# A change to a kernel

A Trainium2 kernel in raw Bass. Each change is traced through the code before it is run; then its result is given, and at the end why.

## The inputs

From the reference program:

~~~python
kernel_name = 'mk_decoder_preln_d1_seqx_r2_07b9dd'
~~~

The reference program's inputs, by name, type and shape:

~~~text
x: float32 [2, 2048, 512]
ctx_1024: float32 [2, 154, 512]
L0_attn_w_qkv: float32 [512, 1536]
L0_attn_proj_matrix: float32 [16, 32, 128]
L0_attn_w_out: float32 [512, 512]
L0_attn_b_out: float32 [512]
L0_xattn_Wq: float32 [512, 512]
L0_xattn_bq: float32 [512]
L0_xattn_Wk: float32 [512, 512]
L0_xattn_bk: float32 [512]
L0_xattn_Wv: float32 [512, 512]
L0_xattn_bv: float32 [512]
L0_xattn_Wo: float32 [512, 512]
L0_xattn_bo: float32 [512]
L0_ffn_router_w: float32 [512, 8]
L0_ffn_w_gate: float32 [8, 512, 256]
L0_ffn_w_up: float32 [8, 512, 256]
L0_ffn_w_down: float32 [8, 256, 512]
L0_ffn_ws_gate: float32 [512, 512]
L0_ffn_ws_up: float32 [512, 512]
L0_ffn_ws_down: float32 [512, 512]
~~~

## The kernel

This version passes the check below. Parts that the changes do not touch are left out, as marked.

~~~python
import itertools
from contextlib import ExitStack
import concourse.bass as bass
import numpy as np
from concourse import mybir
F32 = mybir.dt.float32
F32R = mybir.dt.float32r
BF16 = mybir.dt.bfloat16
ALU = mybir.AluOpType
ACT = mybir.ActivationFunctionType
AX = mybir.AxisListType
P = 128
HI, LO = 0, 1
PASSES = ((HI, HI), (HI, LO), (LO, HI))
D = 512
C = D // P
H = 16
HD = D // H
HG = P // HD
G = H // HG
F = 128
TB = 512
TT = TB // P
KEYS = 154
KREM = KEYS - P
KPAD = 32
CTXW = P + KPAD + P
# ... lines 28 to 30 left out
UNITS = E + 2
# ... lines 32 to 35 left out
QSLOTS = 8
# ... lines 37 to 44 left out
def x3_part(x3_dram, n):
    per = C * TB // X3_PART
    return x3_dram[n // per][:, n % per * X3_PART:(n % per + 1) * X3_PART]
def constants():
    ident = np.eye(P, dtype=np.float32)
# ... lines 50 to 56 stand in the diff
            spread[32 * quad[p] + g, g, p] = 1
    pick = (np.arange(P)[:, None] % HD == np.arange(E)).astype(np.float32)
# ... lines 59 to 65 stand in the diff
def decoder_kernel(nc, a, out):
    NB = a["x"].shape[0]
    BLK = a["x"].shape[1] // TB
    NBLK = NB * BLK
    x_blk = a["x"].rearrange("b (k t p) d -> (b k) p t d", t=TT, p=P)
    out_bat = out.rearrange("b (n p) d -> b p n d", p=P)
# ... lines 72 to 78 stand in the diff
    with ExitStack() as whole:
        ident = whole.enter_context(nc.sbuf_tensor("ident", [P, P], F32))
        half = whole.enter_context(nc.sbuf_tensor("half", [P, TT], F32))
        bk = whole.enter_context(nc.sbuf_tensor("bk", [P, C], F32))
        stage = whole.enter_context(nc.sbuf_tensor("stage", [P, 3 * C * D], F32))
        q_out = [whole.enter_context(nc.semaphore(f"q_out{n}")) for n in range(2)]
        xq_out = [whole.enter_context(nc.semaphore(f"xq_out{n}")) for n in range(2)]
        x2_out = [whole.enter_context(nc.semaphore(f"x2_out{n}")) for n in range(2)]
        x3_out = whole.enter_context(nc.semaphore("x3_out"))
        first = First()
        first.bk = bk
        with ExitStack() as places:
            def place(name, shape, dt=F32):
                return places.enter_context(nc.sbuf_tensor("first_" + name, shape, dt))
            place("skipped", [P, 2 * FT * D * 2])
            with nc.sbuf_tensor("first_keys", [P, H * (P + KPAD)], F32), nc.sbuf_tensor("first_ctx", [P, C, CTXW], F32) as ctx:
# ... lines 95 to 100 left out
        for name in ("ctx_in", "x_in", "const_in", "sum_set", "w_hi", "w_lo", "t_set"):
            first.sems[name] = whole.enter_context(nc.semaphore("first_" + name))
        with ExitStack() as linear:
            kv_w = linear.enter_context(nc.sbuf_tensor("kv_w", [P, NB, H, HD], F32))
            ks_w = linear.enter_context(nc.sbuf_tensor("ks_w", [P, NB, H, HD], F32))
            f_w = linear.enter_context(nc.sbuf_tensor("f_w", [3 * HD, H, F], F32R))
            qk3 = linear.enter_context(nc.sbuf_tensor("qk3", [3 * HD, H, TB], F32R))
            q_in = [linear.enter_context(nc.semaphore(f"li_q_in{g}")) for g in range(G)]
            with nc.sbuf_tensor("w_kv", [P, 2, 2, C, D], F32R) as w_kv:
                pass
            qp = linear.enter_context(nc.sbuf_tensor("qp", [P, QSLOTS, TB], F32))
            with nc.sbuf_tensor("qp_rest", [P, H - QSLOTS, TB], F32) as qp_rest:
                pass
            wq = linear.enter_context(nc.sbuf_tensor("wq", [P, 2, C, D], F32R))
# ... lines 115 to 123 stand in the diff
    def __init__(self):
        self.sems = {}
def a_rows(stage, f, row, half):
    at = (2 * row + half) * 2 * P
    return unit_slot(stage, f)[:, at:at + 2 * P]
def load_group(sp, q_dram, b, g, q3, landed):
    cols = slice(g * HG * TB, (g + 1) * HG * TB)
    for r, part in enumerate((HI, LO, HI)):
        sp.dma_start(q3[r * HD:(r + 1) * HD].bitcast(F32).rearrange("p h t -> p (h t)")[:, cols],
                     q_dram[b, part][:, cols]).then_inc(landed, 16)
def project(nc, a, NBLK, BLK, x_blk, q_dram, ident, f_w, k3, q_in, q_out, kv_w, ks_w, w_kv, first_heads, half,
            stage):
    NB = NBLK // BLK
    STEPS = G * TT
# ... lines 138 to 180 left out
    for key in itertools.chain(*LAST_STEPS):
# ... lines 182 to 184 left out
    JOBS = [(0, "T", t) for t in range(TT)]
# ... lines 186 to 190 left out
    for key in JOBS:
# ... lines 192 to 194 left out
    with ExitStack() as ctx:
        def sb(name, shape, dt=F32):
            return ctx.enter_context(nc.sbuf_tensor("pr_" + name, shape, dt))
        def sem(name):
            return ctx.enter_context(nc.semaphore("pr_" + name))
# ... lines 200 to 217 left out
        f_in, next_in, const_in, const_set = sem("f_in"), sem("next_in"), sem("const_in"), sem("const_set")
        zero_set = sem("zero_set")
# ... lines 220 to 225 left out
        def bank_of(key):
            return pj[POS[key] % BANKS]
# ... lines 228 to 237 left out
        with nc.Block() as block:
# ... lines 239 to 405 left out
                def norm(m, t):
                    dve.wait_ge(rstd_set, m + 1)
                    nc.vector.tensor_scalar(x[:, t], x[:, t], mv[:, t, 0:1], rstd[:, t:t + 1],
                                            ALU.subtract, ALU.mult).then_inc(xn_set, 1)
# ... lines 410 to 510 left out
            def _(pe):
                def bank_free(key):
                    n = POS[key] - BANKS
                    if n >= 0 and JOBS[n][1] == "V":
                        pe.wait_ge(act_read, ACT_AT[JOBS[n]])
                    elif n >= 0:
                        pe.wait_ge(dve_read, DVE_AT[JOBS[n]])
                def piece(key, lo, hi):
# ... lines 519 to 523 left out
                    for n in range(lo, hi):
# ... lines 525 to 534 left out
                        else:
                            c, (s, m) = n // 3, PASSES[n % 3]
                            g = key[2]
                            cols = slice(g * P, (g + 1) * P)
# ... lines 539 to 578 left out
                def kv(i, n):
# ... lines 580 to 584 left out
                    first, last = i % BLK == 0 and n == 0, i % BLK == BLK - 1 and t == TT - 1
# ... lines 586 to 617 left out
                            head(HG * (g - 1) + t)
                for t in range(TT):
# ... lines 620 to 637 stand in the diff
        m = {"XQ": i - 1, "ND": i + 1 if job[1] < G - 1 else i}.get(job[0], i)
        return m if 0 <= m < NBLK else None
    JOBS = []
    for i in range(-1, NBLK + 1):
        for s in range(SLOTS):
            for job in PLAN[s]:
                m = block_of(i, job)
                if job[0] != "ND" and m is not None and (len(job) == 2 or job[2] == 0):
                    JOBS.append((m, *job[:2]))
    POS = {key: n for n, key in enumerate(JOBS)}
    with ExitStack() as ctx:
        def sb(name, shape, dt=F32):
            return ctx.enter_context(nc.sbuf_tensor("li_" + name, shape, dt))
        def sem(name):
            return ctx.enter_context(nc.semaphore("li_" + name))
        wo = sb("wo", [P, 2, C, D], F32R)
# ... lines 654 to 661 stand in the diff
        den = sb("den", [P, 2, TB])
        xq = sb("xq", [P, 2, 2, TB], F32R)
# ... lines 664 to 668 left out
        pause = sb("pause", [P, 1])
        h_bank = [ctx.enter_context(nc.psum_tensor(f"li_h_bank{n}", [P, 512], F32)) for n in range(HBANKS)]
# ... lines 671 to 692 stand in the diff
            engine.wait_ge(num_full, n // HG + 1 if n < QSLOTS else (n + H - QSLOTS) // HG + 1)
        def turns(slot):
# ... lines 695 to 697 left out
        with nc.Block() as block:
            @block.sync
            def _(sp):
                def load_q(b, g):
                    sp.wait_ge(h_full, H * (b - 2) + HG * (g + 1))
                    if b == NBLK - 1 and g == 0:
                        for landed in q_out:
                            sp.wait_ge(landed, 16 * Q_DMAS * NBLK)
                    load_group(sp, q_dram, b, g, q3, q_in[g])
                def query_out(m, g):
# ... lines 708 to 720 stand in the diff
                        sp.wait_ge(o_taken, TT * (i + 1))
                        sp.dma_start(x1_dram[i], x[:].rearrange("p t d -> p (t d)")).then_inc(x1_out, 16)
                    if now and s == 7 and i + 1 < NBLK:
                        sp.wait_ge(x1_out, 16 * (i + 1))
                        sp.wait_ge(xn_set, TT * (i + 1))
                        sp.dma_start(x[:], x_blk[i + 1]).then_inc(x_in, 16)
                    if i == NBLK - 1 and s == 0:
                        sp.wait_ge(h_full, H * (NBLK - 1))
# ... lines 729 to 731 left out
                    if i == 0 and s == 7:
                        sp.wait_ge(wo_lo, 1)
                        sp.wait_ge(wq_lo, 1)
                        for n, name in enumerate(("WkT", "WvT", "WoT")):
                            sp.dma_start(staged(stage, n), a[name].rearrange("(c p) n -> p c n", p=P)).then_inc(next_in, 16)
                turns(slot)
                sp.wait_ge(next_in, 48)
                sp.wait_ge(scaled, 1)
                sp.wait_ge(x1_out, 16 * NBLK)
            @block.gpsimd
# ... lines 742 to 762 stand in the diff
                        pool.wait_ge(norm_hi, G * i + g + 1)
                        nc.gpsimd.tensor_tensor(u_att[:, LO, g], num[:, g], u_att[:, HI, g].bitcast(F32), ALU.subtract)\
                            .then_inc(norm_lo, 1)
# ... lines 766 to 772 left out
            def _(act):
                def take_num(b, g):
                    act.wait_ge(num_full, G * b + g + 1)
                    if b:
                        act.wait_ge(norm_lo, G * (b - 1) + g + 1)
                    nc.scalar.copy(num[:, g], p_num[:]).then_inc(num_taken, 1)
# ... lines 779 to 797 stand in the diff
                        act.wait_ge(xq_full, G * i)
                    elif t == 0:
                        for out in q_out:
                            act.wait_ge(out, 16 * Q_DMAS * NBLK)
                    act.wait_ge(t_full, TT * i + t + 1)
                    nc.scalar.copy(u_ln[:, HI, :, t * P:(t + 1) * P],
# ... lines 804 to 810 stand in the diff
                    nc.scalar.activation(xq[:, g % 2, HI], bank_of(m, "XQ", g)[:], ACT.Identity, bias=bq[:, g:g + 1])\
                        .then_inc(xq_hi, 1)
                def slot(i, s, ahead, now, behind):
                    if i == -1 and s == 0:
                        nc.scalar.copy(wo[:, HI], staged(stage, 1)).then_inc(wo_hi, 1)
                    for h in range(PER * s, PER * (s + 1) if ahead else 0):
# ... lines 817 to 824 stand in the diff
                            .then_inc(bent_set, 1)
                        act.wait_ge(bent_set, n + 1)
                        nc.scalar.activation(qp[:, n % QSLOTS], qp[:, n % QSLOTS], ACT.Exp, scale=-1.0)\
                            .then_inc(exp_set, 1)
                    if i == 0 and s == 3:
                        act.wait_ge(num_full, G)
                        nc.scalar.copy(wq[:, HI], staged(stage, 2)).then_inc(wq_hi, 1)
                    if now and s == 0:
# ... lines 833 to 855 stand in the diff
                    if (ahead or i == -1) and s == 7:
                        take_num(i + 1, 2)
                    if now and s == 7:
                        turned(i, 2)
                        turned(i, 3)
                turns(slot)
            @block.vector
            def _(dve):
# ... lines 864 to 874 stand in the diff
                    dve.wait_ge(o_full, n + 1)
                    nc.vector.tensor_tensor(x[:, t], x[:, t], bank_of(i, "O", t)[:], ALU.add).then_inc(o_taken, 1)
                    dve.wait_ge(o_taken, n + 1)
                    nc.vector.bn_stats(stats[:, t], x[:, t]).then_inc(stats_set, 1)
                    dve.wait_ge(stats_set, n + 1)
                    nc.vector.tensor_copy(pause[:], half[:, 0:1])
                    nc.vector.bn_aggr(mv[:, t], stats[:, t]).then_inc(aggr_set, 1)
                    dve.wait_ge(aggr_set, 2 * n + 1)
                    nc.vector.tensor_scalar(mv[:, t, 1:2], mv[:, t, 1:2], EPS, None, ALU.add).then_inc(aggr_set, 1)
                def norm(i, t):
                    n = TT * i + t
                    dve.wait_ge(rstd_set, n + 1)
                    if n >= 2:
                        dve.wait_ge(t_full, n - 1)
                    nc.vector.tensor_scalar(xn[:, t % 2], x[:, t], mv[:, t, 0:1], rstd[:, t:t + 1],
                                            ALU.subtract, ALU.mult).then_inc(xn_set, 1)
                def turned(i, t):
                    part = slice(t * P, (t + 1) * P)
                    dve.wait_ge(turn_hi, TT * i + t + 1)
                    nc.vector.tensor_tensor(u_ln[:, LO, :, part], bank_of(i, "T", t)[:].rearrange("p (c n) -> p c n", c=C),
                                            u_ln[:, HI, :, part].bitcast(F32), ALU.subtract).then_inc(turn_lo, 1)
# ... lines 896 to 900 left out
                def query(m, g):
                    dve.wait_ge(xq_hi, G * m + g + 1)
                    nc.vector.scalar_tensor_tensor(xq[:, g % 2, LO], bank_of(m, "XQ", g)[:], bq[:, g:g + 1],
                                                   xq[:, g % 2, HI].bitcast(F32), ALU.add, ALU.subtract)\
                        .then_inc(xq_taken, 1)
                def slot(i, s, ahead, now, behind):
# ... lines 907 to 922 stand in the diff
                    if s == 3 and behind:
# ... lines 924 to 943 stand in the diff
                            .then_inc(wo_lo, 1)
                    if i == 2 and s == 3:
                        dve.wait_ge(next_in, 48)
                        nc.vector.tensor_scalar(staged(stage, 0), staged(stage, 0), float(HD) ** -0.5, None, ALU.mult)\
                            .then_inc(scaled, 1)
                    if i == 0 and s == 3:
# ... lines 950 to 961 stand in the diff
                def bank_free(key):
                    n = POS[key] - BANKS
                    if n >= 0:
                        m, kind, index = JOBS[n]
                        pe.wait_ge(TAKEN[kind], 4 * m + index + 1)
                def head(b, h):
                    n = H * (b - 1) + h
                    if h % HG == 0:
                        pe.wait_ge(q_in[h // HG], 48 * (b + 1))
# ... lines 971 to 973 left out
                def attend_group(b, g):
# ... lines 975 to 980 left out
                    for j in range(HG):
                        mm = nc.tensor.matmul(p_den[j * HD:(j + 1) * HD, :], ks_w[:, b // BLK, HG * g + j], slot_of(j),
# ... lines 983 to 985 left out
                        pe.wait_ge(num_taken, n)
                    for j in range(HG):
# ... lines 988 to 1001 stand in the diff
                    if i == 0 and t == 0 and lo == 0:
                        pe.wait_ge(wo_lo, 1)
                    for n in range(lo, hi):
                        g, (s, m) = n // 3, PASSES[n % 3]
                        if t == 0 and n % 3 == 0:
                            pe.wait_ge(norm_lo, G * i + g + 1)
                        mm = nc.tensor.matmul(bank_of(i, "O", t)[:], u_att[:, s, g, t * P:(t + 1) * P], wo[:, m, g],
# ... lines 1009 to 1015 left out
                        mm = nc.tensor.transpose(bank_of(i, "T", t)[:, c * P:(c + 1) * P], xn[:, t % 2, c * P:(c + 1) * P],
                                                 ident[:])
                    mm.then_inc(t_full, 1)
                def queries(i, g, lo, hi):
# ... lines 1020 to 1027 left out
                        mm = nc.tensor.matmul(bank_of(i, "XQ", g)[:], wq[:, s, c, g * P:(g + 1) * P], u_ln[:, m, c],
                                              start=(n == 0), stop=(n == MM - 1))
                    if hi == MM:
                        mm.then_inc(xq_full, 1)
                def slot(i, s, ahead, now, behind):
                    for h in range(PER * s, PER * (s + 1) if ahead else 0):
                        head(i + 1, h)
                    for job in PLAN[s]:
# ... lines 1036 to 1042 stand in the diff
    if part == FT:
        return units[e][:, 2 * C * FE:UNIT]
    return units[e][:, 0:2 * C * FE].rearrange("p (c f n) -> p f c n", f=FT, n=P)[:, part]
def unit_slot(stage, part):
    return stage[:, part * X3_PART:(part + 1) * X3_PART]
def attend_cross(nc, a, NB, BLK, x1_dram, xq_dram, x2_dram, x3_dram, rec_dram, xq_out, x2_out, x3_out, ident, half, stage,
                 first):
    NBLK = NB * BLK
    N = G * NBLK
    QRING = 3
    K3 = 3 * HD
    KW = P + KPAD
    SU = HG + 1
    PIECES = [[(t, j) for j in range(3)] for t in range(TT)] + [[(t, 3) for t in range(3)], [(3, 3)]]
    MU = len(PIECES)
    SBANKS, TBANKS, BANKS = 3, 2, 2
    ON_ACT = (0, 3)
    ON_DVE = (1, 2, 4)
    O_LAG, T_LAG = 5, 6
    STEPS = range(-1, N + T_LAG)
# ... lines 1063 to 1070 left out
    JOBS = [("CK", 0, g) for g in range(G)] + [("CV", 0, n) for n in range(2)]
# ... lines 1072 to 1078 left out
    for key in JOBS:
        at = ACT_AT if key[0] in ("T", "R") else DVE_AT
        at[key] = len(at) + 1
    with ExitStack() as ctx:
        def sb(name, shape, dt=F32):
            return ctx.enter_context(nc.sbuf_tensor("cr_" + name, shape, dt))
        def sem(name):
            return ctx.enter_context(nc.semaphore("cr_" + name))
        wo = sb("wo", [P, 2, C, D], F32R)
        k_w = sb("k_w", [K3, NB, HG, G, KW], F32R)
        v_w = sb("v_w", [P, NB, D])
        v_rem = sb("v_rem", [P, NB, G, HG, HD])
        bias = sb("bias", [P, D])
# ... lines 1092 to 1104 stand in the diff
        den = sb("den", [P, 2, TT, H])
        top = sb("top", [P, 2, TT, HG])
        small = sb("small", [P, 2 * HG])
# ... lines 1108 to 1112 left out
        s_bank = [ctx.enter_context(nc.psum_tensor(f"cr_s_bank{n}", [P, 512], F32)) for n in range(SBANKS)]
        t_bank = [ctx.enter_context(nc.psum_tensor(f"cr_t_bank{n}", [P, 512], F32)) for n in range(TBANKS)]
        bank = [ctx.enter_context(nc.psum_tensor(f"cr_bank{n}", [P, 512], F32)) for n in range(BANKS)]
        p_num = ctx.enter_context(nc.psum_tensor("cr_p_num", [P, 512], F32))
        w_hi, w_lo, const_in, late_in, zero_set = sem("w_hi"), sem("w_lo"), sem("const_in"), sem("late_in"), sem("zero_set")
        next_in, ctx_in, bk_set = sem("next_in"), first.sems["ctx_in"], sem("bk_set")
        k_hi, v_set, k_in = sem("k_hi"), sem("v_set"), sem("k_in")
        x_in = [sem(f"x_in{n}") for n in range(2)]
        q_in = [sem(f"q_in{n}") for n in range(QRING)]
        filled, dve_read, act_read = sem("filled"), sem("dve_read"), sem("act_read")
# ... lines 1123 to 1129 stand in the diff
        rstd_set, xn_set = sem("rstd_set"), sem("xn_set")
        wk, wv, wo_raw = [staged(stage, n) for n in range(3)]
        K_COLS = 2 * G * KW
        rough = (num[:, 0].rearrange("p g t -> p (g t)"), stage[:, 2 * C * D:3 * C * D])
# ... lines 1134 to 1142 left out
        def bank_of(*key):
            return bank[POS[key] % BANKS]
# ... lines 1145 to 1153 left out
        with nc.Block() as block:
            @block.sync
            def _(sp):
                def load_q(n):
# ... lines 1158 to 1162 left out
                    src = xq_dram[n // G].rearrange("s (j d) (g t) -> s d g j t", j=HG, g=G)
# ... lines 1164 to 1184 left out
                def spread_rec(i):
                    sp.wait_ge(act_read, ACT_AT[("R", i)])
                    sp.dma_start(rec_dram[i], rec_row[:]).then_inc(row_out, 16)
                    sp.wait_ge(row_out, 16 * (i + 1))
                    if i:
                        sp.wait_ge(divided, TT * i)
                    rows = rec_dram[i].rearrange("(g j) t -> j g t", j=HG)
                    for j in range(HG):
                        sp.dma_start(rec[j * HD:(j + 1) * HD], rows[j:j + 1].broadcast_to([HD, G, TB])).then_inc(rec_in, 16)
# ... lines 1194 to 1208 left out
                        .then_inc(first.sems["const_in"], 16)
# ... lines 1210 to 1218 left out
                for n in STEPS:
# ... lines 1220 to 1231 left out
                    if live(n) and n % G == G - 1:
                        spread_rec(n // G)
                    if live(n - T_LAG) and (n - T_LAG) % TT == TT - 1:
# ... lines 1235 to 1242 stand in the diff
                    elif m >= TT:
                        pool.wait_ge(x_in[m % 2], 16 * (m // 2 - 1))
                    nc.gpsimd.tensor_tensor(x[:, m % TT], x[:, m % TT], bias[:], ALU.add).then_inc(xb_set, 1)
                def normalise(m):
                    i, cols = m // TT, tile_cols(m)
                    if m % TT == 0:
                        pool.wait_ge(num_taken, G * (i + 1))
                        pool.wait_ge(rec_in, 16 * HG * (i + 1))
                    nc.gpsimd.tensor_tensor(num[:, i % 2, :, cols], num[:, i % 2, :, cols], rec[:, :, cols], ALU.mult)\
                        .then_inc(divided, 1)
                def normalised_high(m):
                    i, cols = m // TT, tile_cols(m)
# ... lines 1255 to 1258 left out
                def normalised_low(m):
                    i, cols = m // TT, tile_cols(m)
# ... lines 1261 to 1267 left out
                def first_sums():
# ... lines 1269 to 1275 left out
                    nc.gpsimd.tensor_tensor(s2, s1, a11, ALU.subtract).then_inc(sum_set, 1)
                    pool.wait_ge(sum_set, 2)
                    nc.gpsimd.tensor_tensor(s4, a12, s2, ALU.subtract).then_inc(sum_set, 1)
                    nc.gpsimd.tensor_tensor(s3, a11, a21, ALU.subtract).then_inc(sum_set, 1)
                def first_low(js):
                    sources = first_sources()
                    for j in js:
                        pool.wait_ge(first.sems["w_hi"], j + 1)
                        nc.gpsimd.tensor_tensor(first.wg[:, 0, j, LO], sources[j], first.wg[:, 0, j, HI].bitcast(F32),
                                                ALU.subtract).then_inc(first.sems["w_lo"], 1)
# ... lines 1286 to 1291 stand in the diff
                        normalised_high(n - 4)
                        normalised_low(n - 4)
# ... lines 1294 to 1301 left out
            def _(act):
                def context(b, g):
                    if b == 0 and g == 0:
                        act.wait_ge(bk_set, 1)
                    act.wait_ge(filled, POS[("CK", b, g)] + 1)
                    nc.scalar.activation(k_nat[b][:, HI, g], bank_of("CK", b, g)[:, 0:KW], ACT.Identity,
# ... lines 1308 to 1320 stand in the diff
                    last.then_inc(s_read, 1)
                def turned_weights(n, j):
                    if n >= 2:
                        act.wait_ge(num_full, n - 1)
                    act.wait_ge(t_full, SU * n + j + 1)
                    nc.scalar.copy(ring[:, n % 2, j], t_bank[(SU * n + j) % TBANKS][:]).then_inc(t_act, 1)
                def rec_out(i):
                    act.wait_ge(filled, POS[("R", i)] + 1)
                    if i:
                        act.wait_ge(row_out, 16 * i)
                    nc.scalar.copy(rec_row[:], bank_of("R", i)[0:H, :]).then_inc(act_read, 1)
                def turned(m):
                    if m % TT == 0 and m:
                        act.wait_ge(x3_out, 16 * (m // TT))
                    act.wait_ge(filled, POS[("T", m)] + 1)
                    nc.scalar.copy(x3[:, :, tile_cols(m)], bank_of("T", m)[:].rearrange("p (c n) -> p c n", c=C))\
                        .then_inc(act_read, 1)
# ... lines 1338 to 1344 left out
                for n in range(-1, N):
                    ahead, now = live(n + 1), live(n)
# ... lines 1347 to 1390 left out
            def _(dve):
# ... lines 1392 to 1439 left out
                def add_out(m):
                    dve.wait_ge(xb_set, m + 1)
                    dve.wait_ge(filled, POS[("O", m)] + 1)
                    nc.vector.tensor_tensor(x[:, m % TT], x[:, m % TT], bank_of("O", m)[:], ALU.add).then_inc(dve_read, 1)
# ... lines 1444 to 1452 left out
                def norm(m):
                    t = m % TT
                    dve.wait_ge(rstd_set, m + 1)
                    if m >= 2:
                        dve.wait_ge(filled, POS[("T", m - 2)] + 1)
                    nc.vector.tensor_scalar(xn[:, m % 2], x[:, t], mv[:, t, 0:1], rstd[:, t:t + 1],
                                            ALU.subtract, ALU.mult).then_inc(xn_set, 1)
# ... lines 1460 to 1509 left out
                def divide(t):
                    cols, at = slice(t * P, (t + 1) * P), (NBLK - 1) % 2
# ... lines 1512 to 1516 left out
                def divided_low(t):
                    cols = slice(t * P, (t + 1) * P)
# ... lines 1519 to 1536 left out
            def _(pe):
                def bank_free(*key):
                    n = POS[key] - BANKS
                    if n >= 0 and JOBS[n] in ACT_AT:
                        pe.wait_ge(act_read, ACT_AT[JOBS[n]])
                    elif n >= 0:
                        pe.wait_ge(dve_read, DVE_AT[JOBS[n]])
# ... lines 1544 to 1557 left out
                def scores(n, v):
# ... lines 1559 to 1565 left out
                    for k, (t, j) in enumerate(PIECES[v]):
                        mm = nc.tensor.matmul(s_bank[at % SBANKS][:, k * KEYS:(k + 1) * KEYS],
                                              q3[:, n % QRING, j, t * P:(t + 1) * P],
                                              k_w[:, n // G // BLK, j, n % G, 0:KEYS],
                                              start=True, stop=True, skip_group_check=True)
                    mm.then_inc(s_full, 1)
                def turn_weights(n, j):
                    at = SU * n + j
                    if at >= TBANKS:
# ... lines 1575 to 1584 stand in the diff
                    i, g = n // G, n % G
                    if g == 0 and i % BLK == 0:
                        pe.wait_ge(v_set, 2 * (i // BLK + 1))
# ... lines 1588 to 1597 left out
                def rests(n):
# ... lines 1599 to 1608 left out
                        mm = nc.tensor.transpose(bank_of("R", i)[:, t * P:(t + 1) * P], rec_tok[:, t], ident[:])
                    mm.then_inc(filled, 1)
                def out_proj(m, lo, hi):
# ... lines 1612 to 1621 left out
                        mm = nc.tensor.matmul(bank_of("O", m)[:], u[:, s, g, tile_cols(m)], wo[:, w, g],
                                              start=(n == 0), stop=(n == 3 * G - 1))
# ... lines 1624 to 1629 left out
                        mm = nc.tensor.transpose(bank_of("T", m)[:, c * P:(c + 1) * P], xn[:, m % 2, c * P:(c + 1) * P],
                                                 ident[:])
# ... lines 1632 to 1636 left out
                for n in STEPS:
                    ahead, now, out = live(n + 1), live(n), live(n - O_LAG)
# ... lines 1639 to 1674 left out
def experts(nc, a, NB, BLK, x2_dram, x3_dram, w_dram, x2_out, x3_out, out_bat, ident,
            stage, first):
    HALVES = NB * BLK // 2
    STEPS = HALVES * UNITS
# ... lines 1679 to 1685 left out
    JOBS = [("LG", 0, 0), ("LG", 0, 1)]
# ... lines 1687 to 1696 left out
    with ExitStack() as ctx:
        def sb(name, shape, dt=F32):
            return ctx.enter_context(nc.sbuf_tensor("ex_" + name, shape, dt))
        def sem(name):
            return ctx.enter_context(nc.semaphore("ex_" + name))
# ... lines 1702 to 1728 left out
        x_in, const_in, sum_set, w_hi, w_lo, t_set = [first.sems[name] for name in ("x_in", "const_in", "sum_set", "w_hi",
                                                                                   "w_lo", "t_set")]
# ... lines 1731 to 1752 left out
        def bank_of(*key):
            return pd[POS[key] % 2]
        with nc.Block() as block:
# ... lines 1756 to 2155 left out
            def _(pe):
                def bank_free(*key):
                    if POS[key] >= 2:
                        pe.wait_ge(d_taken, POS[key] - 1)
# ... lines 2160 to 2234 left out
def kernel(**inputs):
    import concourse.bacc as bacc
    from concourse.bass_utils import run_bass_kernel_spmd
    f = {k.removeprefix("L0_"): np.asarray(v) for k, v in inputs.items()}
    proj = f["attn_proj_matrix"]
    features = np.zeros((P, G, HG, F), np.float32)
    for h in range(H):
        g, j = h // HG, h % HG
# ... lines 2243 to 2249 stand in the diff
    ups = list(f["ffn_w_up"]) + np.split(f["ffn_ws_up"], 2, axis=1)
    downs = list(f["ffn_w_down"]) + np.split(f["ffn_ws_down"], 2, axis=0)
    units = [np.concatenate([chunks(g), chunks(u), chunks(d)], 1) for g, u, d in zip(gates, ups, downs)]
    router = np.zeros((D, P), np.float32)
# ... lines 2254 to 2272 left out
~~~

## The check

Each version is built for the chip and then run in the instruction-level simulator with its race detector on. The run must end, and the outputs must be finite and agree with the reference within bounds. A version can fail by a data race, a semaphore race, a deadlock, NaN or inf, wrong values, a read of memory that it has not written, or a refusal by the build. The simulator fills memory that was never written with NaN and refuses most reads of bytes that still belong to an earlier tile.

## Change 1, to the kernel above

~~~diff
--- before.py
+++ after.py
@@ -50,7 +50,7 @@
     quad = np.arange(P) // HD
     key = np.arange(P) % HD
     mask = (quad[:, None] == np.arange(HG)).astype(np.float32)
-    mask_keys = (np.arange(P)[:, None] % HG == np.arange(HG)) * (np.arange(P) // HG < KREM)[:, None]
+    mask_keys = mask * (key < KREM)[:, None]
     spread = np.zeros((P, G, P), np.float32)
     for g in range(G):
         for p in range(P):
@@ -59,7 +59,7 @@
     lower = np.zeros((P, E, E), np.float32)
     for e in range(E):
         lower[:, e, :e] = 1
-    small = np.concatenate([mask, mask_keys], 1).astype(np.float32)
+    small = np.concatenate([mask, mask_keys], 1)
     return {
         "ident": ident, "small": small, "spread": spread.reshape(P, -1), "lower": lower.reshape(P, -1), "pick": pick,
     }
@@ -72,7 +72,7 @@
     x2_dram = nc.dram_tensor("x2_scratch", [NBLK, P, TT * D], F32).ap()
     q_dram = nc.dram_tensor("q_scratch", [NBLK, 2, HD, H * TB], F32).ap()
     x1_dram = nc.dram_tensor("x1_scratch", [NBLK, P, TT * D], F32).ap()
-    rec_dram = nc.dram_tensor("rec_scratch", [NBLK, H, TB], F32).ap()
+    rec_dram = nc.dram_tensor("rec_scratch", [2, NBLK, H, TB], F32).ap()
     xq_dram = nc.dram_tensor("xq_scratch", [NBLK, 2, P, C * TB], F32).ap()
     x3_dram = nc.dram_tensor("x3_scratch", [NBLK, P, C * TB], F32).ap()
     w_dram = nc.dram_tensor("w_scratch", [UNITS, FT, P, 7, 2, 2 * P], F32).ap()
@@ -115,9 +115,9 @@
             def first_heads(h):
                 return qp[:, h] if h < QSLOTS else qp_rest[:, h - QSLOTS]
             project(nc, a, NBLK, BLK, x_blk, q_dram, ident, f_w, qk3, q_in, q_out, kv_w, ks_w, w_kv, first_heads, half, stage)
-            attend_linear(nc, a, NBLK, BLK, x_blk, q_dram, x1_dram, xq_dram, ident, f_w, qk3, q_in, q_out, xq_out, kv_w, ks_w, qp,
+            attend_linear(nc, a, NBLK, BLK, x_blk, q_dram, x1_dram, xq_dram, rec_dram[0], ident, f_w, qk3, q_in, q_out, xq_out, kv_w, ks_w, qp,
                           first_heads, wq, half, stage, first)
-        attend_cross(nc, a, NB, BLK, x1_dram, xq_dram, x2_dram, x3_dram, rec_dram, xq_out, x2_out, x3_out, ident, half, stage,
+        attend_cross(nc, a, NB, BLK, x1_dram, xq_dram, x2_dram, x3_dram, rec_dram[1], xq_out, x2_out, x3_out, ident, half, stage,
                      first)
         experts(nc, a, NB, BLK, x2_dram, x3_dram, w_dram, x2_out, x3_out, out_bat, ident, stage, first)
 class First:
@@ -620,18 +620,18 @@
                     head(HG * (G - 1) + t)
                     piece((1, "KS"), HG * t, HG * (t + 1))
                 piece((1, "KV"), 0, length((1, "KV")))
-def attend_linear(nc, a, NBLK, BLK, x_blk, q_dram, x1_dram, xq_dram, ident, f_w, q3, q_in, q_out, xq_out, kv_w, ks_w, qp,
+def attend_linear(nc, a, NBLK, BLK, x_blk, q_dram, x1_dram, xq_dram, rec_dram, ident, f_w, q3, q_in, q_out, xq_out, kv_w, ks_w, qp,
                   first_heads, wq, half, stage, first):
     SLOTS, PER, HBANKS, BANKS = 8, 2, 3, 3
     MM = C * len(PASSES)
     PLAN = {
         0: [("ND", 3), ("XQ", 0, 0, 12)],
         1: [("XQ", 1, 0, 12)],
-        2: [("R", 0), ("R", 1), ("R", 2), ("R", 3), ("XQ", 2, 0, 12)],
-        3: [("ND", 0), ("O", 0, 0, 12)],
-        4: [("O", 1, 0, 12), ("O", 2, 0, 6)],
-        5: [("ND", 1), ("O", 2, 6, 12), ("O", 3, 0, 12)],
-        6: [("XQ", 3, 0, 12), ("T", 0), ("T", 1)],
+        2: [("XQ", 2, 0, 12)],
+        3: [("ND", 0), ("XQ", 3, 0, 12)],
+        4: [("O", 0, 0, 12), ("O", 1, 0, 6)],
+        5: [("ND", 1), ("O", 1, 6, 12), ("O", 2, 0, 12)],
+        6: [("O", 3, 0, 12), ("T", 0), ("T", 1)],
         7: [("ND", 2), ("T", 2), ("T", 3)],
     }
     def block_of(i, job):
@@ -654,8 +654,7 @@
         u_att = sb("u_att", [P, 2, C, TB], F32R)
         num = sb("num", [P, G, TB])
         u_ln = sb("u_ln", [P, 2, C, TB], F32R)
-        spread = sb("spread", [P, G, P], F32R)
-        rec = sb("rec", [P, 2, TB], F32R)
+        rec = sb("rec", [P, G, TB])
         bias = sb("bias", [P, D])
         x = sb("x", [P, TT, D])
         xn = sb("xn", [P, 2, D])
@@ -671,22 +670,21 @@
         bank = [ctx.enter_context(nc.psum_tensor(f"li_bank{n}", [P, 512], F32)) for n in range(BANKS)]
         p_num = ctx.enter_context(nc.psum_tensor("li_p_num", [P, 512], F32))
         p_den = ctx.enter_context(nc.psum_tensor("li_p_den", [P, 512], F32))
-        const_in, next_in, spread_set, scaled = sem("const_in"), sem("next_in"), sem("spread_set"), sem("scaled")
+        const_in, next_in, scaled = sem("const_in"), sem("next_in"), sem("scaled")
         wo_hi, wo_lo, wq_hi, wq_lo = sem("wo_hi"), sem("wo_lo"), sem("wq_hi"), sem("wq_lo")
         x_in, x1_out = sem("x_in"), sem("x1_out")
         h_full, bent_set, exp_set, qp_set = sem("h_full"), sem("bent_set"), sem("exp_set"), sem("qp_set")
         tiny_set = sem("tiny_set")
         den_full, den_set, recip_set = sem("den_full"), sem("den_set"), sem("recip_set")
-        rec_hi, rec_set = sem("rec_hi"), sem("rec_set")
+        row_out, rec_in = sem("row_out"), sem("rec_in")
         num_full, num_taken = sem("num_full"), sem("num_taken")
-        r_full, r_taken, norm_hi, norm_lo = sem("r_full"), sem("r_taken"), sem("norm_hi"), sem("norm_lo")
+        divided, norm_hi, norm_lo = sem("divided"), sem("norm_hi"), sem("norm_lo")
         o_full, o_taken, t_full, turn_hi, turn_lo = (sem("o_full"), sem("o_taken"), sem("t_full"), sem("turn_hi"),
                                                      sem("turn_lo"))
         xq_full, xq_hi, xq_taken = sem("xq_full"), sem("xq_hi"), sem("xq_taken")
         xb_set, stats_set, aggr_set = sem("xb_set"), sem("stats_set"), sem("aggr_set")
         rstd_set, xn_set = sem("rstd_set"), sem("xn_set")
-        TAKEN = {"XQ": xq_taken, "R": r_taken, "O": o_taken, "T": turn_lo}
-        spread_raw = den[:, 0].rearrange("p (g n) -> p g n", g=G)
+        TAKEN = {"XQ": xq_taken, "O": o_taken, "T": turn_lo}
         def bank_of(i, kind, n):
             return bank[POS[(i, kind, n)] % BANKS]
         def slot_free(engine, n):
@@ -708,13 +706,24 @@
                     sp.wait_ge(xq_taken, G * m + g + 1)
                     sp.dma_start(xq_dram[m].rearrange("s p n -> p s n")[:, :, g * TB:(g + 1) * TB],
                                  xq[:, g % 2].bitcast(F32)).then_inc(xq_out[g % 2], 16)
-                sp.dma_start(spread_raw.rearrange("p g n -> p (g n)"), a["spread"]).then_inc(const_in, 16)
                 sp.dma_start(bq[:], a["bqT"]).then_inc(const_in, 16)
                 sp.dma_start(bias[:], a["b_out"].broadcast_to([P, D])).then_inc(const_in, 16)
                 sp.dma_start(x[:], x_blk[0]).then_inc(x_in, 16)
+                def spread_rec(i):
+                    sp.wait_ge(recip_set, 2 * (i + 1))
+                    for j in range(HG):
+                        sp.dma_start(rec_dram[i, j * G:(j + 1) * G], den[j * HD:j * HD + G, 1]).then_inc(row_out, 16)
+                    sp.wait_ge(row_out, 16 * HG * (i + 1))
+                    if i:
+                        sp.wait_ge(divided, G * i)
+                    rows = rec_dram[i].rearrange("(j g) t -> j g t", j=HG)
+                    for j in range(HG):
+                        sp.dma_start(rec[j * HD:(j + 1) * HD], rows[j:j + 1].broadcast_to([HD, G, TB])).then_inc(rec_in, 16)
                 def slot(i, s, ahead, now, behind):
-                    if behind and s in (1, 2, 3, 7):
-                        query_out(i - 1, (1, 2, 3, 7).index(s))
+                    if now and s == 1:
+                        spread_rec(i)
+                    if behind and s in (1, 2, 3, 4):
+                        query_out(i - 1, s - 1)
                     if i >= 0 and i + 2 < NBLK and s in (2, 4, 6, 7):
                         load_q(i + 2, (2, 4, 6, 7).index(s))
                     if now and s == 6:
@@ -742,21 +751,12 @@
             def _(pool):
                 nc.gpsimd.memset(tiny[:], 1e-8).then_inc(tiny_set, 1)
                 pool.wait_ge(tiny_set, 1)
-                pool.wait_ge(const_in, 48)
+                pool.wait_ge(const_in, 32)
                 def add_bias(i, t):
                     if t == 0:
                         pool.wait_ge(x_in, 16 * (i + 1))
                     nc.gpsimd.tensor_tensor(x[:, t], x[:, t], bias[:], ALU.add).then_inc(xb_set, 1)
-                def reciprocal_low(i, n):
-                    cols = slice(n * TB // 2, (n + 1) * TB // 2)
-                    pool.wait_ge(rec_hi, 2 * i + n + 1)
-                    nc.gpsimd.tensor_tensor(rec[:, LO, cols], den[:, 1, cols], rec[:, HI, cols].bitcast(F32),
-                                            ALU.subtract).then_inc(rec_set, 1)
                 for i in range(NBLK):
-                    if i == 0:
-                        pool.wait_ge(spread_set, 1)
-                    reciprocal_low(i, 0)
-                    reciprocal_low(i, 1)
                     add_bias(i, 0)
                     add_bias(i, 1)
                     for g in range(G):
@@ -779,19 +779,14 @@
                 def take_den(i):
                     if i == 0:
                         act.wait_ge(tiny_set, 1)
-                        act.wait_ge(spread_set, 1)
                     act.wait_ge(den_full, G * (i + 1))
                     if i:
-                        act.wait_ge(rec_set, 2 * i)
+                        act.wait_ge(recip_set, 2 * i)
                     nc.scalar.activation(den[:, 0], p_den[:], ACT.Identity, bias=tiny[:]).then_inc(den_set, 1)
-                def reciprocal_high(i, n):
-                    cols = slice(n * TB // 2, (n + 1) * TB // 2)
-                    act.wait_ge(recip_set, 2 * i + n + 1)
-                    nc.scalar.copy(rec[:, HI, cols], den[:, 1, cols]).then_inc(rec_hi, 1)
                 def normalised(i, g):
                     if g == 0:
                         act.wait_ge(o_full, TT * i) if i else None
-                    act.wait_ge(r_taken, G * i + g + 1)
+                    act.wait_ge(divided, G * i + g + 1)
                     nc.scalar.copy(u_att[:, HI, g], num[:, g]).then_inc(norm_hi, 1)
                 def turned(i, t):
                     if t == 0 and i:
@@ -804,7 +799,7 @@
                                    bank_of(i, "T", t)[:].rearrange("p (c n) -> p c n", c=C)).then_inc(turn_hi, 1)
                 def query(m, g):
                     if m == 0 and g == 0:
-                        act.wait_ge(const_in, 48)
+                        act.wait_ge(const_in, 32)
                     if m or g >= 2:
                         act.wait_ge(xq_out[g % 2], 16 * (2 * m + g // 2))
                     act.wait_ge(xq_full, G * m + g + 1)
@@ -817,8 +812,6 @@
                         n = H * i + h
                         if now and s == 0 and h == 1:
                             take_den(i)
-                        if now and s == 1 and h == PER + 1:
-                            reciprocal_high(i, 1)
                         slot_free(act, n)
                         act.wait_ge(h_full, n + 1)
                         nc.scalar.activation(qp[:, n % QSLOTS], h_bank[n % HBANKS][:], ACT.Relu, scale=-1.0)\
@@ -833,23 +826,19 @@
                         if not ahead:
                             take_den(i)
                         take_num(i, G - 1)
-                    if now and s == 0:
-                        reciprocal_high(i, 0)
                     if behind and s == 0:
                         query(i - 1, 0)
-                    if now and s == 1 and not ahead:
-                        reciprocal_high(i, 1)
                     if behind and s == 1:
                         query(i - 1, 1)
-                    if now and s == 2:
+                    if behind and s == 2:
+                        query(i - 1, 2)
+                    if behind and s == 3:
+                        query(i - 1, 3)
+                    if now and s == 3:
                         for g in range(G):
                             normalised(i, g)
-                    if behind and s == 2:
-                        query(i - 1, 2)
                     if (ahead or i == -1) and s in (3, 5):
                         take_num(i + 1, (s - 3) // 2)
-                    if behind and s == 6:
-                        query(i - 1, 3)
                     if now and s == 6:
                         turned(i, 0)
                         turned(i, 1)
@@ -864,11 +853,13 @@
                 def reciprocal(i, n):
                     cols = slice(n * TB // 2, (n + 1) * TB // 2)
                     dve.wait_ge(den_set, i + 1)
+                    if i:
+                        dve.wait_ge(row_out, 16 * HG * i)
                     nc.vector.reciprocal(den[:, 1, cols], den[:, 0, cols]).then_inc(recip_set, 1)
                 def normalise(i, g):
                     dve.wait_ge(num_taken, G * i + g + 1)
-                    dve.wait_ge(r_full, G * i + g + 1)
-                    nc.vector.tensor_tensor(num[:, g], num[:, g], bank_of(i, "R", g)[:], ALU.mult).then_inc(r_taken, 1)
+                    dve.wait_ge(rec_in, 16 * HG * (i + 1))
+                    nc.vector.tensor_tensor(num[:, g], num[:, g], rec[:, g], ALU.mult).then_inc(divided, 1)
                 def add_out(i, t):
                     n = TT * i + t
                     dve.wait_ge(xb_set, n + 1)
@@ -907,16 +898,13 @@
                     first, second = [(lambda h=h: head(i + 1, h)) if ahead else (lambda: None)
                                      for h in range(PER * s, PER * (s + 1))]
                     if i == -1 and s == SLOTS - 1:
-                        dve.wait_ge(const_in, 48)
-                        nc.vector.tensor_copy(spread[:], spread_raw).then_inc(spread_set, 1)
+                        dve.wait_ge(const_in, 32)
                     if s == 1 and now:
                         reciprocal(i, 1)
                     if s == 6 and now:
-                        add_out(i, 3)
+                        add_out(i, 2)
                     if s == 2 and behind:
                         query(i - 1, 1)
-                    if s == 2 and now:
-                        normalise(i, 0)
                     first()
                     if s == 1 and behind:
                         query(i - 1, 0)
@@ -924,20 +912,24 @@
                         query(i - 1, 2)
                     if s == 0 and now:
                         reciprocal(i, 0)
-                    if s == 2 and now:
+                    if s == 3 and now:
+                        normalise(i, 0)
                         normalise(i, 1)
+                    if s == 4 and behind:
+                        query(i - 1, 3)
+                    if s == 6 and now:
+                        norm(i, 1)
+                    second()
+                    if s == 3 and now:
                         normalise(i, 2)
+                        normalise(i, 3)
                     if s == 4 and now:
                         add_out(i, 0)
+                    if s == 5 and now:
+                        add_out(i, 1)
+                        norm(i, 0)
                     if s == 6 and now:
                         norm(i, 2)
-                    if s == 6 and behind:
-                        query(i - 1, 3)
-                    second()
-                    if s == 2 and now:
-                        normalise(i, 3)
-                    if s == 6 and now:
-                        norm(i, 3)
                     if i == -1 and s == 0:
                         dve.wait_ge(wo_hi, 1)
                         nc.vector.tensor_tensor(wo[:, LO], staged(stage, 1), wo[:, HI].bitcast(F32), ALU.subtract)\
@@ -950,12 +942,14 @@
                         dve.wait_ge(wq_hi, 1)
                         nc.vector.tensor_tensor(wq[:, LO], staged(stage, 2), wq[:, HI].bitcast(F32), ALU.subtract)\
                             .then_inc(wq_lo, 1)
-                    if s in (4, 5) and now:
-                        add_out(i, s - 3)
-                        norm(i, s - 4)
-                    if s in (6, 7) and now:
-                        turned(i, 2 * s - 12)
-                        turned(i, 2 * s - 11)
+                    if s == 6 and now:
+                        add_out(i, 3)
+                        turned(i, 0)
+                        turned(i, 1)
+                        norm(i, 3)
+                    if s == 7 and now:
+                        turned(i, 2)
+                        turned(i, 3)
                 turns(slot)
             @block.tensor
             def _(pe):
@@ -988,14 +982,6 @@
                         mm = nc.tensor.matmul(p_num[j * HD:(j + 1) * HD, :], kv_w[:, b // BLK, HG * g + j], slot_of(j),
                                               start=True, stop=True, skip_group_check=True)
                     mm.then_inc(num_full, 1)
-                def spread_out(i, g):
-                    bank_free((i, "R", g))
-                    if g == 0:
-                        pe.wait_ge(rec_set, 2 * (i + 1))
-                    for s in (HI, LO):
-                        mm = nc.tensor.matmul(bank_of(i, "R", g)[:], spread[:, g], rec[:, s], start=(s == HI),
-                                              stop=(s == LO))
-                    mm.then_inc(r_full, 1)
                 def out_proj(i, t, lo, hi):
                     if lo == 0:
                         bank_free((i, "O", t))
@@ -1036,7 +1022,7 @@
                         m = block_of(i, job)
                         if m is None:
                             continue
-                        {"XQ": queries, "ND": attend_group, "R": spread_out, "O": out_proj, "T": transposes}[job[0]](
+                        {"XQ": queries, "ND": attend_group, "O": out_proj, "T": transposes}[job[0]](
                             m, *job[1:])
                 turns(slot)
 def unit_part(units, e, part):
@@ -1092,13 +1078,14 @@
         xn = sb("xn", [P, 2, D])
         q3 = sb("q3", [K3, QRING, HG, TB], F32R)
         u = sb("u", [P, 2, C, TB], F32R)
-        prob = sb("prob", [P, 2, TT, KW, HG])
+        prob = sb("prob", [P, 2, TT, HG, KEYS])
         ring = sb("ring", [P, 2, SU, TB])
         num = sb("num", [P, 2, G, TB])
         x = sb("x", [P, TT, D])
         x3 = sb("x3", [P, C, TB])
+        rest_w = sb("rests", [P, TT, HG, KPAD])
+        rec_tok = sb("rec_tok", [P, TT, P])
         rec = sb("rec", [P, G, TB])
-        rec_tok = sb("rec_tok", [P, TT, P])
         rec_row = sb("rec_row", [H, TB])
         ctx_t = sb("ctx_t", [P, C, CTXW])
         bv = sb("bv", [P, D])
@@ -1123,7 +1110,7 @@
         s_full, top_set, s_read = sem("s_full"), sem("top_set"), sem("s_read")
         t_full, t_act, t_dve = sem("t_full"), sem("t_act"), sem("t_dve")
         num_full, num_taken = sem("num_full"), sem("num_taken")
-        rec_set, row_out, rec_in = sem("rec_set"), sem("row_out"), sem("rec_in")
+        rec_set, row_out, rec_in, rests_set = sem("rec_set"), sem("row_out"), sem("rec_in"), sem("rests_set")
         divided, norm_hi, norm_lo = sem("divided"), sem("norm_hi"), sem("norm_lo")
         last_divided, last_hi, last_lo = sem("last_divided"), sem("last_hi"), sem("last_lo")
         xb_set, moment_set = sem("xb_set"), sem("moment_set")
@@ -1235,8 +1222,15 @@
                         store_x3((n - T_LAG) // TT)
             @block.gpsimd
             def _(pool):
-                nc.gpsimd.memset(prob[:], 0.0).then_inc(zero_set, 1)
+                nc.gpsimd.memset(rest_w[:], 0.0).then_inc(zero_set, 1)
                 nc.gpsimd.memset(rec_tok[:], 0.0).then_inc(zero_set, 1)
+                def place_rests(n):
+                    if n == 0:
+                        pool.wait_ge(zero_set, 1)
+                    else:
+                        pool.wait_ge(t_full, SU * n)
+                    pool.wait_ge(s_read, MU * (n + 1))
+                    nc.gpsimd.tensor_copy(rest_w[:, :, :, 0:KREM], prob[:, n % 2, :, :, P:KEYS]).then_inc(rests_set, 1)
                 def add_bias(m):
                     if m == 0:
                         pool.wait_ge(late_in, 32)
@@ -1286,6 +1280,7 @@
                 for n in range(N):
                     if live(n - T_LAG):
                         reciprocal_std(n - T_LAG)
+                    place_rests(n)
                     if live(n - 4):
                         normalise(n - 4)
                         add_bias(n - 4)
@@ -1308,13 +1303,11 @@
                                          bias=bk[:, g:g + 1]).then_inc(k_hi, 1)
                 def weights(n, v):
                     i, g = n // G, n % G
-                    if n == 0 and v == 0:
-                        act.wait_ge(zero_set, 1)
                     if n >= 2 and v == 0:
                         act.wait_ge(t_full, SU * (n - 1))
                     act.wait_ge(top_set, MU * n + v + 1)
                     for at, (t, j) in enumerate(PIECES[v]):
-                        last = nc.scalar.activation(prob[:, n % 2, t, 0:KEYS, j],
+                        last = nc.scalar.activation(prob[:, n % 2, t, j, 0:KEYS],
                                                     s_bank[(MU * n + v) % SBANKS][:, at * KEYS:(at + 1) * KEYS], ACT.Exp,
                                                     bias=top[:, n % 2, t, j:j + 1],
                                                     accum_out=den[:, i % 2, t, g * HG + j:g * HG + j + 1])
@@ -1575,10 +1568,12 @@
                         pe.wait_ge(*t_taken((at - TBANKS) // SU, (at - TBANKS) % SU))
                     if j == 0:
                         pe.wait_ge(s_read, MU * n + TT)
-                    elif j >= HG - 1:
+                    elif j == HG - 1:
                         pe.wait_ge(s_read, MU * (n + 1))
+                    elif j == HG:
+                        pe.wait_ge(rests_set, n + 1)
                     for t in range(TT):
-                        src = prob[:, n % 2, t, 0:P, j] if j < HG else prob[:, n % 2, t, P:KW].rearrange("p k j -> p (k j)")
+                        src = prob[:, n % 2, t, j, 0:P] if j < HG else rest_w[:, t].rearrange("p j k -> p (j k)")
                         mm = nc.tensor.transpose(t_bank[at % TBANKS][:, t * P:(t + 1) * P], src, ident[:])
                     mm.then_inc(t_full, 1)
                 def heads(n):
@@ -2243,7 +2238,7 @@
         features[j * HD:(j + 1) * HD, g, j] = proj[h]
     ctx = f["ctx_1024"].transpose(0, 2, 1)
     rest = np.concatenate([ctx[:, :, P:], np.repeat(ctx[:, :, -1:], KPAD - KREM, 2)], 2)
-    ctx_t = np.concatenate([ctx[:, :, :P], rest, np.repeat(rest, HG, 2)], 2)
+    ctx_t = np.concatenate([ctx[:, :, :P], rest, rest, rest, rest, rest], 2)
     def chunks(w):
         return w.reshape(-1, P, w.shape[1]).transpose(1, 0, 2).reshape(P, -1)
     gates = list(f["ffn_w_gate"]) + np.split(f["ffn_ws_gate"], 2, axis=1)
~~~

### Trace

1. Hunks in order.
 - Host: `mask_keys` becomes quadrant-major, and `small` loses a cast.
 - `rec_dram` gains a leading 2; linear gets `[0]`, cross gets `[1]`.
 - Linear `PLAN`: "R" jobs go, XQ3 moves to slot 3, O jobs move later.
 - Linear buffers: `spread` goes, and `rec` becomes `[P,G,TB]` F32.
 - Linear semaphores: `row_out`, `rec_in`, `divided` replace five others; `TAKEN` loses "R".
 - SP: `spread_rec`, new `query_out` slots. Pool, ACT, DVE, PE: reciprocal split removed, slots moved, `const_in` 48 to 32.
 - Cross: `prob` becomes `[P,2,TT,HG,KEYS]`; new `rest_w`, `rests_set`, `place_rests`; the transpose source changes.
 - Host: `ctx_t` tiles `rest` four times.

2. Is `const_in` 32 the right count? The spread DMA is gone; `bq` and `bias` remain, 2 × 16 = 32. Pool, ACT and DVE all wait for 32. Agreed.

3. Does the reciprocal reach the right partitions? The denominator of group g, head j sat in row 32j+g, as `spread[32 * quad[p] + g, g, p] = 1` selected it. SP writes `den[j*HD:j*HD+G, 1]`, shape [4,512], to rows j*4..j*4+3. These are read back as `"(j g) t -> j g t"`, and `rec[j*HD:(j+1)*HD]` takes row j as [32,4,512]. So `rec[32j+x, g]` holds row 32j+g. All 128 partitions of `rec` are written before `normalise` reads them.

4. Ordering of that path, i=0. ACT `take_den(0)` gives den_set 1; DVE halves give recip_set 1, 2; SP waits for 2, sends four DMAs, waits row_out 64, and reads DRAM back into `rec`, giving rec_in 64. DVE waits for 64. The Trainium skill's DMA page says only the full increment proves landing; both waits take the full sum, and no later batch is in flight.
 For i=1: reciprocal waits row_out 64 before overwriting `den[:,1]`; `take_den(1)` waits recip_set 2 before overwriting `den[:,0]`; SP waits divided 4 before overwriting `rec`, and those four normalises had already passed rec_in 64. For the last block, DVE itself waits for its rec_in. The order holds.

5. PSUM banks under the new plan. Block 0 has jobs O0..O3, T0..T3. A middle i adds XQ0..XQ3 in front: twelve jobs on three banks. Each job waits for the one three before it: XQ3 on XQ0, O0 on XQ1, O1 on XQ2, O2 on XQ3, O3 on O0, T0 on O1, T1 on O2, T2 on O3, T3 on T0. DVE takes XQ0..3 in slots 1, 2, 3, 4, O0 in 4, O1 in 5, O2 at the start of 6. `TAKEN[kind]` at 4m+index+1 is monotone since every kind is taken in index order. `xq_taken` follows `xq_hi`, so ACT's read of the bank is covered too.

6. Does slot 6 close into a cycle? PE: heads, O3 (needs O0, slot 4), T0 (norm 0 in slot 5, O1), T1 (norm 1, O2). DVE: add_out 2, head, norm 1, head, norm 2 (needs t_full 4i+1, T0), add_out 3 (O3, already issued before T0), turned 0 and 1, norm 3 (t_full 4i+2, T1). T1 needs only norm 1 and O2, both earlier on DVE. ACT turns 0 and 1 in the same slot. SP's slot-6 x1 store waits for all add_outs, and the reload of `x` in slot 7 waits xn_set 4(i+1). No cycle.

7. Could SP's blocking `spread_rec(i)` at slot 1 stall its own inputs? It needs reciprocal(i,1), first in DVE's slot 1, and den_full from ND3 in PE slot 0. Queued behind it is `query_out(i-1,0)`, needed by ACT `query(i-1,2)` in slot 2 through xq_out[0]. Nothing DVE needs before reciprocal(i,1) waits for that. Before it on SP, slot 7 of i-1 needs norm(i-1,3), DVE slot 6, and heads of block i. XQ3's ACT read needs query_out(i-1,1) at SP slot 2, its own slot being 3. The chain runs forward.

8. `u_ln` and `num` reuse. `turned(i,0)` waits xq_full 4i, now met after slot 3. ACT `normalised(i,g)` waits divided 4i+g+1; Pool's low part follows norm_hi; `take_num(i+1,g)` waits norm_lo. These give each overwrite its reader's completion.

9. Removed waits. `spread_set` guarded the `den[:,0]` alias `spread_raw`, which is gone. ACT's zero_set wait guarded a memset of `prob`, also gone; columns 0:154 of every (t,j) are now written by the six pieces before any read.

10. `rest_w`: n=0 waits zero_set 1 (the first memset is that of `rest_w`) and s_read 6; n=1 waits t_full 5, so all five transposes of group 0 ended, and s_read 12. PE at j=HG waits rests_set n+1. Does ACT overwrite `prob[n%2]` under Pool's copy? weights(2) waits t_full 5; that fifth transpose followed rests_set 1, so the copy of group 0 is complete. The same chain serves the last group. Operands are SBUF, [128,4,4,26] on both sides, legal for GpSimd. The 6 pad columns stay zero.

11. Layout of the remainder. Transposed row is j*32+k; host `ctx_t` puts copy j at columns 160+32j+k; `mask_keys` is (p//32==j)·(p%32<26). All three agree, so `v_rem` is consistent. `small` stays float32, since float32 times bool is float32. Width 128+5·32=288=CTXW.

12. Could Pool block in `place_rests(n)` on its own later work? weights(n) run one step ahead (`live(n + 1)`), and normalise(n-4) behind it serves older blocks. The schedules at 1347 to 1390 are left out; the printed lags show no back edge.

13. Space. Linear: −6144 +8192, large margin. Cross, NB=2 assumed: base 25152; wo 16384, k_w 20480, v_w 4096, v_rem 4096, bias 2048, xn 4096, q3 24576, u 16384 reach 117312. prob 19712, ring 20480, num 16384, x 8192, x3 8192, rest_w 2048, rec_tok 2048, rec 8192, rec_row 2048, ctx_t 4608, bv 2048, den 512, top 128, small 32 reach 211936. About 212,800 bytes are usable, leaving about 900 for the five left-out lines 1108 to 1112, which seem to be statistics of tens of bytes. Growth is 1280. It is tight, but no printed line overruns. Likewise `First`'s aliases (lines 95 to 100) sit at fixed addresses while ring to x3 shift by −768; those lines are left out, so no fault can be stated.

14. Weighing. No ordering or value fault was found. The residual risks are the cross space and unseen aliases. The riskiest new access is PE's read of `rest_w` with its reuse by Pool, closed by `pe.wait_ge(rests_set, n + 1)` and `pool.wait_ge(t_full, SU * n)`. The forecast is that the version passes.

Verdict before the run: it passes the check (chance of passing: 80 in 100).

### Result

The version failed with a data race.

~~~text
RaceCondition: Single-core race (core 0)
WRITE(cr_rests) without proper synchronization with prior op READ(li_xq) that updates xq_out0 to 256, but this WRITE only waited on xq_out0 >= 240. The prior op is SDMA packets on HWDGE queue of SP (qSPDynamicHW) engines 0,1,2,3,4,5,6,7,8,9,10,11,12,13,14,15 (#548 on engine 0).
Prior Instruction I-6048 :  SP DMACopy wait:S[li_xq_taken]>=31 out=[dt.float32@xq_scratch_set+3671040:[[2048, 128], [262144, 2], [1, 512]]] in=[dt.float32@li_xq_set:[[2048, 128], [512, 2], [1, 512]]] queue=qSPDynamicHW mode=Copy oob_is_err=True cce_op=AluOpType.bypass single_packet=False ant_dge_precooked=True  update:S[xq_out0]+=16
Current Instruction I-10171 :  PL Memset out=[dt.float32@cr_rests_set:[[512, 128], [1, 512]]] mode=Const constant=0  update:S[cr_zero_set]++1
~~~

## Trying a fix

The message names Pool's memset of `rest_w` against SP's DMA that reads `li_xq`. `li_xq_taken>=31` is 4·7+2+1, so that read is `query_out(7, 2)`, whose completion brings `xq_out0` to 256. The memset knows only 240, the count that ACT's `query(7, 2)` waited for; no line at the end of the linear phase waits for the last store. With NB=2 and the printed order of tensors, `li_xq` starts at byte 191040 and slot 0 ends at 195136. `rest_w` covers 190272 to 192320 and `rec_tok` 192320 to 194368. The added `rest_w` line and the moved `rec_tok` line brought both memsets there; `rec_tok` formerly started at 199232, past `li_xq`. A repair can give Pool the full completion count before either memset. Waiting there covers both. The same wait on `xq_out[1]` covers slot 1, only 768 bytes further on, whose last store is equally unwaited.

~~~diff
--- before.py
+++ after.py
@@ -1223,4 +1223,6 @@
             @block.gpsimd
             def _(pool):
+                for landed in xq_out:
+                    pool.wait_ge(landed, 16 * G * NBLK // 2)
                 nc.gpsimd.memset(rest_w[:], 0.0).then_inc(zero_set, 1)
                 nc.gpsimd.memset(rec_tok[:], 0.0).then_inc(zero_set, 1)
~~~

Each parity receives two stores a block, so 16·4·8/2 is 256, the value that the last store gives. Both memsets then follow every read of `li_xq`. SP issued those stores in the linear phase, so the waits cannot deadlock, and nothing printed raises the count further. What remains is what this race may have hidden: the left-out aliases of `First` against the tensors shifted by 768 bytes, and the narrow space of the cross phase, which the build has accepted. Chance of passing: 77 in 100.

The patched version passed the check.

The run confirms that the added waits close the race, and it shows no second fault; the patched version was not run on a chip. This cures the fault and keeps the whole change. The run does not show that both waits are needed: by the printed layout `xq_out[0]` alone covers the two memsets. Given up is overlap of the memsets with the last query stores. The same waits could stand after SP's `sp.wait_ge(x1_out, 16 * NBLK)`.

## Why change 1 failed

The deciding rule is on the DMA page of the Trainium skill: only the full semaphore count shows that a DMA has finished, so for a compute write, such as this memset, a store's source stays in use until then when, as here, no later DMA of its queue is known complete either.

Before the change, addresses alone kept the two memsets clear of the open store. Counted from the common base, `prob` lay at 92160 to 112640 and `rec_tok` at 174080 to 176128, while `xq` ended at 172032.

A run on the chip could give wrong values: zeros could enter the stored queries if the DMA still reads.

The trace in hindsight. Step 10 checked `rest_w` only from its memset onward. It never asked who had last used those bytes. Step 13 laid the cross buffers out in bytes, noted that "ring to x3 shift by −768", and worried only about the total space and `First`'s aliases. It did not lay the linear buffers beside them, though both start at the same base and the printed shapes with its NB=2 suffice.

Step 7 had `query_out` in hand but did not ask who waits for the last store on each `xq_out`.

Step 14 therefore named the wrong access as riskiest: the first write to `rest_w`, not PE's read of it, was the open one, and its forecast of a pass was false. Step 9 cleared the removed `prob` memset without seeing that its replacement runs at a new address. The patched version leaves the later ordering that step 10 traced untouched.

To carry over. When a change moves or adds a buffer, compute its byte range against the buffers that held those bytes before. For each overlap, check that every DMA that reads or writes the old bytes is known to be complete before the first new write.
